# A change to a kernel

A Trainium2 kernel in raw Bass. Each change is traced through the code before it is run; then its result is given, and at the end why.

## The inputs

From the reference program:

~~~python
kernel_name = 'mk_perceiver_d1_seqx_r8_b6b185'
~~~

The reference program's inputs, by name, type and shape:

~~~text
x: float32 [16, 32, 512]
ctx_4096: float32 [16, 512, 512]
L0_xattn_W_lin1: float32 [64, 256]
L0_xattn_b_lin1: float32 [64]
L0_xattn_W_lin2: float32 [64, 256]
L0_xattn_b_lin2: float32 [64]
L0_xattn_W_conv1: float32 [32, 64]
L0_xattn_W_conv2: float32 [64, 64]
L0_xattn_W_conv3: float32 [32, 128]
L0_attn_norm_w: float32 [512]
L0_attn_in_proj_w: float32 [18560, 512]
L0_attn_conv_w: float32 [10240, 4]
L0_attn_conv_b: float32 [10240]
L0_attn_dt_bias: float32 [128]
L0_attn_A_log: float32 [128]
L0_attn_Dp: float32 [128]
L0_attn_gnorm_w: float32 [8192]
L0_attn_out_proj_w: float32 [512, 8192]
L0_ffn_w1q: float32 [1376, 128]
L0_ffn_a1: float32 [2, 512]
L0_ffn_b1: float32 [1376, 2]
L0_ffn_w3q: float32 [1376, 128]
L0_ffn_a3: float32 [2, 512]
L0_ffn_b3: float32 [1376, 2]
L0_ffn_w2q: float32 [512, 344]
L0_ffn_a2: float32 [2, 1376]
L0_ffn_b2: float32 [512, 2]
~~~

## The kernel

This version passes the check below. Parts that the changes do not touch are left out, as marked.

~~~python
from contextlib import ExitStack
import concourse.bass as bass
from concourse import mybir
F32 = mybir.dt.float32
F16 = mybir.dt.float16
BF16 = mybir.dt.bfloat16
I32 = mybir.dt.int32
ALU = mybir.AluOpType
ACT = mybir.ActivationFunctionType
X = mybir.AxisListType.X
B, S, D = 16, 32, 512
N = D
C = S
NT = N // 128
M = 4
K = 10
HALF = K // 2
BITS = 10
LEAD = HALF
PTS = 3
SUBS = 15
GROUPS = 12
GP = PTS * SUBS
PADN = GP * GROUPS
NSUB = (N - LEAD) // PTS + 2
GC = 32 * SUBS
RES = 3
RUNS = (0, 0, LEAD), (LEAD + 1, LEAD, N)
EXT = (LEAD + 1) * K + N + HALF - 1
# ... lines 30 to 33 left out
TOK = B * S
TT = TOK // 128
DT = D // 128
# ... lines 37 to 65 left out
def chain(eng, sem):
    count = [0]
    def link(ins):
        count[0] += 1
        ins.then_inc(sem, 1)
        eng.wait_ge(sem, count[0])
        return ins
    return link
def norm_and_keys(nc, io, scratch, mv_key, st_key, keys_in, weights, latn, fixed):
    with ExitStack() as ctx:
# ... lines 76 to 78 left out
        def sem(name):
            used.append(ctx.enter_context(nc.semaphore(name)))
            return used[-1]
# ... lines 82 to 94 left out
        P64 = B * N // 128
        A = sb("A", [128, 4, 3, P64], I32)
# ... lines 97 to 118 left out
        q_out = sem("q_out")
# ... lines 120 to 134 left out
        def load_keys(eng, m):
            for r in range(2):
                row = scratch["pk"][m, 2 * r:2 * r + 2, :].rearrange("(r h) (b n) -> r (h b) n", h=2, b=B)
                for tile, at in ((mv_key, 32 * m + r), (st_key, 32 * m + 2 + r)):
                    eng.dma_start(tile[at:at + 1, :, :, 0:N].rearrange("r h b n -> r (h b) n"), row).then_inc(keys_in, 16)
        @block.sync
        def _(sp):
# ... lines 142 to 149 left out
            sp.dma_start(scratch["q"], ci[:, :]).then_inc(q_out, 16)
            sp.wait_ge(q_out, 16)
# ... lines 152 to 199 left out
        def _(dve):
# ... lines 201 to 207 left out
            link(v.tensor_tensor(d, cmax, cmin, ALU.subtract))
# ... lines 209 to 211 left out
            for whole, high, low in ((d, dh, dl), (s, sh, sl)):
                link(v.tensor_scalar(high.bitcast(I32), whole.bitcast(I32), -4096, None, ALU.bitwise_and))
                link(v.tensor_tensor(low, whole, high, ALU.subtract))
            link(v.tensor_tensor(t0, sh, dh, ALU.mult))
            link(v.tensor_scalar(e, t0, -1.0, 1023.0, ALU.mult, ALU.add))
            for a, b in ((sh, dl), (sl, dh), (sl, dl)):
                link(v.tensor_tensor(t1, a, b, ALU.mult))
                link(v.tensor_tensor(e, e, t1, ALU.subtract))
            link(v.tensor_tensor(t1, e, r, ALU.mult))
            link(v.tensor_tensor(s, s, t1, ALU.add))
            link(v.tensor_scalar(cv[:, :], co[:, :], cmin, s, ALU.subtract, ALU.mult))
# ... lines 223 to 225 left out
            link(v.tensor_tensor(cf[:, :], cf[:, :], cg[:, :], ALU.subtract))
# ... lines 227 to 236 left out
            for t in range(4):
                last = v.tensor_scalar(latn[:, t, :], lat[:, t, :], mv[:, t, 0:1], rstd[:, t:t + 1],
                                       ALU.subtract, ALU.mult)
# ... lines 240 to 272 left out
            flat = A[:, :, :, :].rearrange("p m k i -> p (m k i)")
            flat2 = A2[:, :, :, :].rearrange("p m k i -> p (m k i)")
            for shift, mask in ((16, 0x030000FF), (8, 0x0300F00F), (4, 0x030C30C3), (2, 0x09249249)):
                link(v.scalar_tensor_tensor(flat2, flat, shift, flat, ALU.logical_shift_left, ALU.bitwise_or))
                link(v.tensor_scalar(flat, flat2, mask, None, ALU.bitwise_and))
# ... lines 278 to 289 left out
            for l, W in enumerate(weights):
# ... lines 291 to 299 left out
                link(v.tensor_tensor(copies[:, C:2 * C], both[:, l, :], coarse[:, l, :], ALU.subtract))
# ... lines 301 to 307 left out
def ranks(nc, io, scratch, rank, mv_key, st_key, keys_in):
    with ExitStack() as ctx:
# ... lines 310 to 312 left out
        def sem(name):
            used.append(ctx.enter_context(nc.semaphore(name)))
            return used[-1]
        sign = sb("sign", [128, 4, N], F16)
        less = sb("less", [128, 4, N], F16)
        tally = sb("tally", [128, 2, B, NT])
# ... lines 319 to 327 left out
        def _(pe):
# ... lines 329 to 331 left out
            for b in range(B):
# ... lines 333 to 345 left out
        def _(dve):
            v = nc.vector
            with dve.Fori(0, B) as b:
                for t in range(NT):
                    for m in (1, 3):
                        dve.wait_ge(compared, b * (M * NT) + (t * M + m + 1))
                        dve.wait_ge(counted, b * (2 * NT) + (2 * t + m // 2 + 1))
                        v.tensor_scalar(less[:, (2 * t + m // 2) % 4, :], diff[:, t % 2, m, :], 0.0, 0.0, ALU.is_lt,
                                        ALU.add, accum_out=rank[:, bass.ds(b + m * B, 1), t]).then_inc(counted, 1)
            dve.wait_ge(signed, B * 2 * NT + 4)
            v.tensor_scalar(rank[:, :, :].rearrange("p (a c) t -> p a c t", a=2)[:, :, 0:B, :], tally[:, :, :, :],
                            -0.5, (N - 1) / 2.0, ALU.mult, ALU.add).then_inc(scaled, 1)
        @block.scalar
        def _(act):
            with act.Fori(0, B) as b:
# ... lines 361 to 364 left out
                        nc.scalar.activation(sign[:, (2 * t + m // 2) % 4, :], diff[:, t % 2, m, :], ACT.Sign,
                                             accum_out=tally[:, m // 2, bass.ds(b, 1), t]).then_inc(signed, 1)
def inverse_root(v, link, out, var, root, tmp):
    link(v.reciprocal(out, root))
    link(v.tensor_tensor(tmp, out, out, ALU.mult))
    link(v.tensor_tensor(tmp, tmp, var, ALU.mult))
    link(v.tensor_scalar(tmp, tmp, -0.5, 1.5, ALU.mult, ALU.add))
    return link(v.tensor_tensor(out, out, tmp, ALU.mult))
def split16(v, link, high, low, whole):
    link(v.tensor_copy(high, whole))
    return link(v.tensor_tensor(low, whole, high, ALU.subtract))
def steps(eng, step, T, U):
    for s in list(range(U)):
        step(s % U, lambda lag, s=s: (s - lag, (s - lag) // U) if 0 <= s - lag < T else None)
    with eng.Fori(1, T // U) as i:
        for k in range(U):
            step(k, lambda lag, k=k: (i * U + (k - lag), i + (k - lag) // U))
    for s in range(T, T + U):
        step(s % U, lambda lag, s=s: (s - lag, (s - lag) // U) if 0 <= s - lag < T else None)
def gather_windows(nc, io, scratch, layer, O, feats, runs, perm, rank, fixed):
    with ExitStack() as ctx:
        def sb(name, shape, dt=F32):
            return ctx.enter_context(nc.sbuf_tensor(name + layer, shape, dt))
        used = []
        def sem(name):
            used.append(ctx.enter_context(nc.semaphore(name + "_gw" + layer)))
            return used[-1]
        H2 = EXT // 2
        ident, rep, place = (fixed[name] for name in ("ident", "rep", "place"))
        fb = sb("fb", [32, 2, N])
        t16 = sb("t16", [128, 2, NT * C], F16)
        l16 = sb("l16", [128, 2, NT * C], F16)
        onehot = sb("onehot", [128, 2, M * NT, EXT], F16)
        apart = sb("apart", [128, 3, EXT], F16)
        minus_rank = sb("minus_rank", [128, M * B, NT])
        unit = sb("unit_g", [128, 1])
        ext = sb("ext", [128, 4, EXT])
        cen = sb("cen", [128, 4, PADN])
        cen16 = sb("cen16", [128, 4, PADN], F16)
        QT = sb("QT", [128, 4, GROUPS, GC], F16)
        ptok = ctx.enter_context(nc.psum_tensor("ptok" + layer, [128, 2, 512], F32))
        pcen = ctx.enter_context(nc.psum_tensor("pcen" + layer, [128, 2, 512], F32))
        pext = ctx.enter_context(nc.psum_tensor("pext" + layer, [128, 2, 2, 512], F32))
        zeroed = sem("zeroed")
        f_in = [sem("f_in0"), sem("f_in1")]
        f_used = sem("f_used")
        tokens_out = sem("tokens_out")
        t16_ready = sem("t16_ready")
        l16_ready = sem("l16_ready")
        hot_ready = sem("hot_ready")
        rank_turned = sem("rank_turned")
        apart_ready = sem("apart_ready")
        late_hot = sem("late_hot")
        gathered = sem("gathered")
# ... lines 419 to 424 stand in the diff
        LATE = M * NT - HOT
        SL = 128 // O
        QO = 16 * (M + 2)
        ZEROS = 6
        ctx.callback(clear, nc, used)
        block = ctx.enter_context(nc.Block())
        def rows(tile, k, at, *dims):
            one = tile[:, k, at:at + 1]
# ... lines 433 to 438 stand in the diff
            c16 = scratch["c16"].rearrange("(m c) (s a x) -> m s c a x", m=2, s=SL, x=PADN)
            a = bass.ds(r * (4 // SL) + k // SL, 1)
            eng.dma_start(c16[m, k % SL][:, a, :].rearrange("c a x -> c (a x)"),
                          cen16[m * C:(m + 1) * C, k, :]).then_inc(q_out[k], 16)
        def store_windows(eng, k, r, m):
            q16 = scratch["q16"].rearrange("(c m) (e a g s x) -> m e s c a g x", m=M, e=SL // 2, g=GROUPS, s=2, x=GC)
            a = bass.ds(r * (4 // SL) + k // SL, 1)
            eng.dma_start(q16[m, k % SL // 2, k % 2][:, a, :, :].rearrange("c a g x -> c (a g) x"),
                          QT[m * C:(m + 1) * C, k, :, :]).then_inc(q_out[k], 16)
        @block.sync
        def _(sp):
            def step(k, at):
                if at(0):
                    b, i = at(0)
                    sp.wait_ge(f_used, b + 1)
                    for s0, n0, n1 in runs:
                        sp.dma_start(fb[:, k % 2, n0:n1], feats[k * C:(k + 1) * C, bass.ds(i, 1), s0:s0 + n1 - n0]
                                     .rearrange("c b n -> c (b n)")).then_inc(f_in[k % 2], 16)
                if at(2):
                    (b, r), k2 = at(2), (k - 2) % 4
                    sp.wait_ge(cen_ready, b + 3)
                    for m in range(2):
                        store_centre(sp, k2, r, m)
                if at(3):
                    (b, r), k3 = at(3), (k - 3) % 4
                    sp.wait_ge(q_v, b * QV + 5 * QV)
                    for m in range(M // 2 if late(b) else M):
                        store_windows(sp, k3, r, m)
            steps(sp, step, B, 4)
            for k in range(4):
                sp.wait_ge(q_out[k], QO * (B // 4) + QO)
        @block.gpsimd
        def _(pool):
            for tile in (cen, cen16):
                nc.gpsimd.memset(tile[:, :, LEAD:LEAD + 1], 0.0).then_inc(zeroed, 1)
                nc.gpsimd.memset(tile[:, :, N + 1:PADN], 0.0).then_inc(zeroed, 1)
            turns = QT[:, :, :, :].rearrange("p k g x -> p k (g x)").rearrange("p k (w x) -> p k w x", x=32 * RES)
            nc.gpsimd.memset(turns[:, :, :, PTS * K * RES:], 0.0).then_inc(zeroed, 1)
            nc.gpsimd.memset(turns[:, :, NSUB // RES:, 0:PTS * K * RES], 0.0).then_inc(zeroed, 1)
# ... lines 478 to 483 stand in the diff
            v.memset(unit[:, :], 1.0).then_inc(rank_turned, 1)
            v.tensor_scalar(minus_rank[:, :, :], rank[:, :, :], -1.0, None, ALU.mult).then_inc(rank_turned, 1)
            dve.sem_inc(l16_ready, 2)
            dve.sem_inc(q_v, 4 * QV)
            def step(k, at):
                if at(0):
                    (b, _), h = at(0), k % 2
                    dve.wait_ge(gathered, b + 1)
                    if not first(b):
                        dve.wait_ge(t16_ready, b + 1)
                        v.tensor_tensor(l16[:, h, :], ptok[:, h, 0:NT * C], t16[:, h, :],
                                        ALU.subtract).then_inc(l16_ready, 1)
                    for mt in range(HOT):
                        if first(b) and mt == HOT // 2:
                            dve.wait_ge(t16_ready, b + 1)
                            v.tensor_tensor(l16[:, h, :], ptok[:, h, 0:NT * C], t16[:, h, :],
                                            ALU.subtract).then_inc(l16_ready, 1)
                        v.tensor_scalar(onehot[:, h, mt, :], place[:, :],
                                        rank[:, bass.ds(b + perm[mt // NT] * B, 1), mt % NT], None,
                                        ALU.is_equal).then_inc(hot_ready, 1)
                if at(1):
                    (b, i), k = at(1), (k - 1) % 4
                    dve.wait_ge(zeroed, ZEROS)
                    dve.wait_ge(ext_ready, b + 3)
# ... lines 508 to 519 stand in the diff
                                    rows(cen, k, 0, (1, PTS), (0, K), (PTS, 2)), ALU.subtract).then_inc(q_v, 1)
            steps(dve, step, B, 4)
        @block.tensor
        def _(pe):
            pe.sem_inc(f_used, 2)
            pe.sem_inc(gathered, 2)
            def step(k, at):
                if at(0):
                    (b, i), h = at(0), k % 2
                    pe.wait_ge(f_in[h], (i * 32 + 16 * (k // 2 + 1)) * len(runs))
                    pe.wait_ge(l16_ready, b + 1)
                    pe.wait_ge(cen_ready, b + 1)
                    for t in range(NT):
                        last = nc.tensor.matmul(ptok[:, h, t * C:(t + 1) * C], fb[:, h, t * 128:(t + 1) * 128],
                                                ident[:, :], start=True, stop=True)
                    last.then_inc(tokens_out, 1)
                    nc.tensor.matmul(pcen[:, h, 0:N], rep[:, :], fb[:, h, :], start=True, stop=True).then_inc(f_used, 1)
                if at(1):
                    (b, _), k = at(1), (k - 1) % 4
                    h = k % 2
                    pe.wait_ge(l16_ready, b + 3)
                    pe.wait_ge(hot_ready, b * HOT + HOT)
                    pe.wait_ge(late_hot, b * LATE + LATE)
                    pe.wait_ge(ext_ready, b + 1)
                    for e in range(2):
                        for n in range(2 * NT):
                            half, t = (t16, l16)[n // NT], n % NT
                            for m in range(M):
                                last = nc.tensor.matmul(pext[m * C:(m + 1) * C, h, e, 0:H2],
                                                        half[:, h, t * C:(t + 1) * C],
                                                        onehot[:, h, m * NT + t, e * H2:(e + 1) * H2],
                                                        start=n == 0, stop=n == 2 * NT - 1)
                    last.then_inc(gathered, 1)
            steps(pe, step, B, 4)
        @block.scalar
        def _(act):
            act.sem_inc(cen_ready, 2)
            act.sem_inc(ext_ready, 2)
            act.wait_ge(zeroed, ZEROS)
            act.wait_ge(rank_turned, 2)
            def distance(b, j):
                mt = HOT + j
                nc.scalar.activation(apart[:, j % 3, :], place[:, :], ACT.Abs,
                                     bias=minus_rank[:, bass.ds(b + perm[mt // NT] * B, 1), mt % NT])\
                    .then_inc(apart_ready, 1)
            def hots(b, h, j0, j1):
                if j0 == 0:
                    distance(b, 0)
                for j in range(j0, j1):
                    if j + 1 < LATE:
                        act.wait_ge(late_hot, b * LATE + max(j - 1, 0))
                        distance(b, j + 1)
                    act.wait_ge(apart_ready, b * LATE + (j + 1))
                    nc.scalar.activation(onehot[:, h, HOT + j, :], apart[:, j % 3, :], ACT.Relu, scale=-1.0,
                                         bias=unit[:, :]).then_inc(late_hot, 1)
            def step(k, at):
                if at(0):
# ... lines 577 to 582 left out
                    nc.scalar.activation(t16[:, h, :], ptok[:, h, 0:NT * C], ACT.Copy).then_inc(t16_ready, 1)
# ... lines 584 to 586 left out
                if at(1):
                    (b, _), k1 = at(1), (k - 1) % 4
                    act.wait_ge(gathered, b + 3)
                    act.wait_ge(q_v, b * QV + QV)
                    nc.scalar.activation(ext[:, k1, :].rearrange("p (e x) -> p e x", e=2), pext[:, k1 % 2, :, 0:H2],
                                         ACT.Copy).then_inc(ext_ready, 1)
                if at(0):
# ... lines 594 to 596 left out
                    act.wait_ge(q_out[k], i * QO + QO)
                    act.wait_ge(q_v, b * QV + QV)
                    for s0, n0, n1 in RUNS:
                        nc.scalar.activation(cen16[:, k, s0:s0 + n1 - n0], pcen[:, h, n0:n1], ACT.Copy)
                        last = nc.scalar.activation(cen[:, k, s0:s0 + n1 - n0], pcen[:, h, n0:n1], ACT.Copy)
                    last.then_inc(cen_ready, 1)
                if at(3) and late(at(3)[0]):
                    (b, r), k3 = at(3), (k - 3) % 4
                    act.wait_ge(q_v, b * QV + 5 * QV)
                    for m in range(M // 2, M):
                        store_windows(act, k3, r, m)
            steps(act, step, B, 4)
def window_attention(nc, io, scratch, layer, O, W, hmax, stat):
    T = B * GROUPS
# ... lines 611 to 616 left out
    BW = 32 * SEG
    PB = 512 // BW
    NBK = -(-SUBS // PB)
    with ExitStack() as ctx:
# ... lines 621 to 625 left out
        def sem(name):
            used.append(ctx.enter_context(nc.semaphore(name + "_wa" + layer)))
            return used[-1]
        maskL = sb("maskL", [128, 128], F16)
        maskR = sb("maskR", [128, GC], F16)
        QX = sb("QX", [128, NQ, SUBS // RES, 4, 32 * RES], F16)
# ... lines 632 to 639 left out
        A = sb("Ap", [128, ND, GC])
        AT = sb("AT", [128, NA, GC])
        Vs = sb("Vs", [128, RV, SUBS * O])
        Hs = sb("Hs", [128, 2, SUBS * PTS * K])
        junk = sb("junk", [128, 2, SUBS * PTS * K])
# ... lines 645 to 672 left out
        def blocks(p, at, width):
            flat = pQ[:, p, :, 0:PB * BW].rearrange("p c (s x) -> p c s x", x=BW)[:, :, :, at:at + width]
            if PB * BW < 512 or SUBS % PB == 0:
                return flat
# ... lines 677 to 681 left out
        def wide(k, c):
            return QM[:, k, c, :].rearrange("p (w x r) -> p w x r", x=32, r=RES)
        def column(c):
            return W["neigh_hi"][:, 32 * c - 32:32 * c].unsqueeze(1).unsqueeze(3).to_broadcast([128, SUBS // RES, 32, RES])
        def valid(tile):
            return tile.rearrange("p (s x) -> p s x", x=32)[:, :, 0:PTS * K]
        @block.sync
        def _(sp):
            q16 = scratch["q16"].rearrange("p (e q s x) -> p e q s x", e=SL // 2, s=2, x=GC)
            c16 = scratch["c16"].rearrange("p (s q x) -> p s q x", s=SL, x=GP)
            def step(k, at):
                if at(0) and k % 2 == 0:
# ... lines 694 to 699 left out
                    for h in range(4):
                        sp.dma_start(QX[32 * h:32 * h + 32, kq:kq + 2, :, h, :].rearrange("p g w x -> p (g w) x"),
                                     src[32 * h:32 * h + 32, :, :].rearrange("p g (w x) -> p (g w) x", w=SUBS // RES))\
                            .then_inc(q_in[kq // 2], 16)
                if at(4) and k % 2 == 0:
                    (t, r), k = at(4), (k - 4) % U
                    if isinstance(t, int) and t == 0:
# ... lines 707 to 713 left out
        def _(pe):
# ... lines 715 to 717 left out
            def scores(k, at):
                if at(0):
                    t, r = at(0)
                    p, kq = k % 2, k % NQ
                    if isinstance(t, int) and t < NQ:
                        pe.wait_ge(wide_ready if t < NQ // 2 else wide_late, (t % (NQ // 2) + 1) * (SEG - 1))
                    qx = [QX[:, kq, u // RES, :, :].rearrange("p h (x r) -> p (h x) r", r=RES)[:, :, u % RES] for u in range(SUBS)]
                    qm = [QM[:, kq, :, :].rearrange("p c (w x r) -> p c w x r", x=32, r=RES)[:, :, u // RES, :, u % RES]
# ... lines 726 to 741 left out
            def mix(k, at):
                if at(5) and (k - 5) % SL == SL - 1:
# ... lines 744 to 750 left out
                    for slot, half in strips:
                        at0 = slot * O + 32 * half
                        out = pH[at0:at0 + 32, p, 0:GC].rearrange("p (s x) -> p s x", x=32)[:, :, 0:PTS * K]\
                            .rearrange("p s (n j) -> p s n j", n=PTS)
                        ctr = CT[:, first + slot, :].rearrange("p (s n) -> p s n", n=PTS).unsqueeze(3)\
                            .to_broadcast([128, SUBS, PTS, K])
# ... lines 757 to 759 left out
                    for u in range(SUBS):
                        for slot, half in strips:
                            at0 = slot * O + 32 * half
                            last = nc.tensor.matmul(pH[at0:at0 + 32, p, 32 * u:32 * u + PTS * K],
                                                    Vs[:, first + slot, u * O + 32 * half:u * O + 32 * half + 32],
                                                    AT[:, (first + slot) % NA, 32 * u:32 * u + PTS * K],
# ... lines 766 to 772 left out
        def _(dve):
# ... lines 774 to 783 left out
            def step(k, at):
# ... lines 785 to 802 left out
                if at(6) and (k - 6) % SL == SL - 1:
# ... lines 804 to 807 left out
                    v.tensor_reduce(hmax[:, bass.ds(q * GP, GP)],
                                    Hs[:, p, :].rearrange("p (n j) -> p n j", j=K), X, ALU.max).then_inc(hmax_done, 1)
            steps(dve, step, T, U)
        @block.gpsimd
        def _(pool):
# ... lines 813 to 820 left out
            def step(k, at):
                if at(1):
# ... lines 823 to 825 left out
                    nc.gpsimd.tensor_tensor(valid(Dm[:, p, :]), valid(Sc[:, p, :]),
                                            mx[:, p, :].unsqueeze(2).to_broadcast([128, SUBS, PTS * K]),
                                            ALU.subtract).then_inc(shifted, 1)
                if at(3):
# ... lines 830 to 832 left out
                    nc.gpsimd.tensor_tensor(valid(A[:, p, :]), valid(E[:, p, :]),
                                            R[:, p, :].unsqueeze(2).to_broadcast([128, SUBS, PTS * K]),
# ... lines 835 to 837 left out
        def _(act):
            act.dma_start(maskL[:, :], io["maskL"]).then_inc(const_in, 16)
            act.dma_start(maskR[:, :], io["maskR"]).then_inc(const_in, 16)
            for k in range(NQ // 2, NQ):
                for c in range(1, SEG):
                    nc.scalar.activation(wide(k, c), column(c), ACT.Copy).then_inc(wide_late, 1)
# ... lines 844 to 848 left out
            def step(k, at):
                if at(1):
# ... lines 851 to 853 left out
                    nc.scalar.activation(like(Sc[:, (k - 1) % ND, :], 32, PTS * K), blocks(p, 0, PTS * K), ACT.Copy)\
                        .then_inc(scores_out, 1)
                if at(1):
# ... lines 857 to 859 left out
                    nc.scalar.activation(like(Vs[:, kv % RV, :], O, O), blocks(p, 32, O), ACT.Copy).then_inc(vs_ready, 1)
                if at(6) and (k - 6) % SL == SL - 1:
                    (t, r), k6 = at(6), (k - 6) % U
                    q, p = pack(r, k6), k6 // SL % 2
                    rows = pH[:, p, 0:GC].rearrange("p (s x) -> p s x", x=32)[:, :, 0:PTS * K]
                    act.wait_ge(mixed, q + 1 + RV // SL)
                    act.wait_ge(hmax_done, q + 1)
                    nc.scalar.activation(Hs[:, p, :].rearrange("p (s x) -> p s x", x=PTS * K), rows, ACT.Copy,
# ... lines 868 to 881 left out
def instance_scales(v, link, dve, A, W, stat, part, mean, var, root, scale, shift, tmp, var_ready, root_ready):
    amax, bias = W["amax"][:, :], W["bias"][:, :]
    link(v.tensor_reduce(part[:, :, :], stat[:, :, :].rearrange("p a (b g) -> p a b g", g=GROUPS), X, ALU.add))
    link(v.tensor_scalar(part[:, :, :], part[:, :, :], 1.0 / (N * K), None, ALU.mult))
    link(v.tensor_tensor(tmp[:, :], part[:, 0, :], part[:, 0, :], ALU.mult))
    link(v.tensor_tensor(var[:, :], part[:, 1, :], tmp[:, :], ALU.subtract))
# ... lines 888 to 895 left out
def instance_norm(nc, io, scratch, layer, O, W, hmax, stat, w, latn):
    A = B * O // 128
    with ExitStack() as ctx:
# ... lines 899 to 901 left out
        def sem(name):
            used.append(ctx.enter_context(nc.semaphore(name + "_in" + layer)))
            return used[-1]
# ... lines 905 to 937 left out
        def _(act):
# ... lines 939 to 945 left out
            for q in range(TT):
                act.wait_ge(joined, q + 1)
                nc.scalar.activation(latn[:, q, :], ph[:, q, :], ACT.Copy).then_inc(kept, 1)
# ... lines 949 to 965 left out
def join_features(nc, io, w, kept, f2, W, stat, x1, row):
    A = B * 2 * C // 128
# ... lines 968 to 972 left out
        def sem(name):
            used.append(ctx.enter_context(nc.semaphore(name)))
            return used[-1]
# ... lines 976 to 1090 left out
def cross_attention(nc, io, scratch, x1, row):
    with ExitStack() as ctx:
        def sb(name, shape, dt=F32):
            return ctx.enter_context(nc.sbuf_tensor(name, shape, dt))
        rank = sb("rank", [128, M * B, NT])
# ... lines 1096 to 1105 left out
        with ExitStack() as kctx:
            mv_key, st_key = (kctx.enter_context(nc.sbuf_tensor(n, [128, 2, B, N + 2], F16)) for n in ("mv_key", "st_key"))
# ... lines 1108 to 1119 left out
def row_norm(nc, v, link, act_sqrt, src, dst, st, mv, tmp):
# ... lines 1121 to 1126 left out
    for t in range(TT):
        link(v.tensor_scalar(dst[:, t, :], src[:, t, :], mv[:, t, 0:1], rstd[:, t:t + 1],
                             ALU.subtract, ALU.mult))
def mamba_prepare(nc, io, scratch, P):
    NB = 2 * GR
    LATE = TAPS - 1
    with ExitStack() as ctx:
# ... lines 1134 to 1136 left out
        def sem(name):
            used.append(ctx.enter_context(nc.semaphore(name)))
            return used[-1]
# ... lines 1140 to 1142 left out
        x1 = P["acc"]
        xin = sb("xin", [128, TT, D])
        hn = sb("hn", [128, TT, D])
        row = P["row"]
        nw = sb("nw", [128, DT])
        wdt = sb("wdt", [128, DT, 128])
# ... lines 1149 to 1154 left out
        W = sb("W_s", [128, 4, DT, 128])
        W16 = sb("W16_s", [128, 4, 2, DT, 128], F16)
        taps = sb("taps_s", [128, NB * 5])
        cv = sb("cv_s", [128, 2, B, S])
# ... lines 1159 to 1167 left out
        hT_ready = sem("hT_ready")
        h_high = sem("h_high")
# ... lines 1170 to 1176 left out
        ln_ready = sem("ln_ready")
        dta_ready = sem("dta_ready")
        dta_turned = sem("dta_turned")
        parts_ready = sem("parts_ready")
        seg_ready = sem("seg_ready")
        decay_ready = sem("decay_ready")
        w_high = sem("w_high_s")
        w_split = sem("w_split_s")
        projected = sem("projected_s")
        tapped = sem("tapped_s")
        conved = sem("conved_s")
        silued = sem("silued_s")
        cb_ready = sem("cb_ready")
        cb_masked = sem("cb_masked")
        v_chain = sem("v_chain_p")
        ctx.callback(clear, nc, used)
        block = ctx.enter_context(nc.Block())
        def channel(t):
            return t // 2 + GR * (t % 2)
        @block.sync
        def _(sp):
            def weights(t):
                sp.dma_start(W[:, t % 4, :, :], io["in_proj"][2 * CT_ + channel(t)]).then_inc(t_in[t % 4], 16)
            sp.dma_start(ident[:, :], io["ident"]).then_inc(i_in, 16)
            for dst, src in ((nw[:, :], io["norm_w"]), (P["conv"][:, :], io["conv"]),
                             (wdt[:, :, :], io["in_proj"][2 * CT_ + 2 * GR]), (hp[:, :], io["head_par"])):
                sp.dma_start(dst, src).then_inc(w_in, 16)
            for t in range(4):
                weights(t)
            sp.dma_start(causal[:, :], io["causal"]).then_inc(l_in, 16)
            sp.dma_start(later[:, :, :], io["later"].bitcast(BF16)).then_inc(l_in, 16)
            for t in range(4, NB):
                sp.wait_ge(w_split, t - 3)
                weights(t)
        @block.scalar
        def _(act):
            def high(t):
                act.wait_ge(t_in[t % 4], 16 * (t // 4 + 1))
                if t >= 4:
                    act.wait_ge(projected, t - 3)
                nc.scalar.activation(W16[:, t % 4, 0, :, :], W[:, t % 4, :, :], ACT.Copy, scale=2.0 ** 10)\
                    .then_inc(w_high, 1)
            def tap(t):
                act.wait_ge(projected, t + 1)
                if t >= 2:
                    act.wait_ge(silued, t - 1)
                c = channel(t) * 5
                nc.scalar.activation(cv[:, t % 2, :, :].rearrange("p b s -> p (b s)"), pr[:, t % 4, :], ACT.Identity,
                                     scale=taps[:, c + LATE:c + TAPS],
                                     bias=P["conv"][:, CT_ * 5 + c + TAPS:CT_ * 5 + c + TAPS + 1]).then_inc(tapped, 1)
            def silu(t):
                act.wait_ge(conved, LATE * (t + 1))
                if t >= 4:
# ... lines 1230 to 1242 stand in the diff
            nc.scalar.activation(sp_[:, 2, :], sp_[:, 1, :], ACT.Exp, scale=-1.0).then_inc(exp_ready, 1)
            act.wait_ge(taps_ready, 1)
            tap(0)
            act.wait_ge(one_ready, 1)
            nc.scalar.activation(sp_[:, 4, :], sp_[:, 3, :], ACT.Ln).then_inc(ln_ready, 1)
            high(4)
            for t in range(NB):
                if t + 1 < NB:
                    tap(t + 1)
                if t + 5 < NB:
                    high(t + 5)
                silu(t)
            for i in range(0, S, 2):
                act.wait_ge(seg_ready, i + 2)
                nc.scalar.activation(P["decay"][:, :, :, i:i + 2].rearrange("p q h i -> p i (q h)"),
                                     pr[:, i % 4:i % 4 + 2, :], ACT.Exp).then_inc(decay_ready, 2)
        @block.vector
        def _(dve):
            v = nc.vector
            link = chain(dve, v_chain)
            def low(t):
                dve.wait_ge(w_high, t + 1)
                v.scalar_tensor_tensor(W16[:, t % 4, 1, :, :], W[:, t % 4, :, :], 2.0 ** 10, W16[:, t % 4, 0, :, :],
                                       ALU.mult, ALU.subtract).then_inc(w_split, 1)
            def conv(t):
                dve.wait_ge(tapped, t + 1)
                raw = pr[:, t % 4, :].rearrange("p (b s) -> p b s", b=B)
                c = channel(t) * 5 + LATE
                for d in range(1, TAPS):
                    if d > 1:
                        dve.wait_ge(conved, t * LATE + d - 1)
                    late = cv[:, t % 2, :, d:]
                    v.scalar_tensor_tensor(late, raw[:, :, 0:S - d], taps[:, c - d:c - d + 1], late,
                                           ALU.mult, ALU.add).then_inc(conved, 1)
            def mask(g):
                dve.wait_ge(l_in, 32)
                dve.wait_ge(cb_ready, g + 1)
                v.tensor_tensor(P["cb"][:, g, :, :], pt[:, 2 + g % 2, :].rearrange("p (q i) -> p q i", q=TT),
                                causal[:, :].unsqueeze(1).to_broadcast([128, TT, 128]), ALU.mult)\
                    .then_inc(cb_masked, 1)
            for t in range(TT):
                last = v.tensor_scalar(hn[:, t, :], x1[:, t, :], row[:, 0, t:t + 1], row[:, 2, t:t + 1],
                                       ALU.subtract, ALU.mult)
            last.then_inc(hn_ready, 1)
            dve.wait_ge(w_in, 16 * 4)
            v.tensor_scalar(taps[:, :], P["conv"][:, CT_ * 5:], 2.0 ** -10, None, ALU.mult).then_inc(taps_ready, 1)
            for d in range(DT):
                dve.wait_ge(turned, d + 1)
                v.tensor_scalar(P["hT"][:, d, :], pt[:, d, :], nw[:, d:d + 1], None, ALU.mult).then_inc(hT_ready, 1)
            for d in range(DT):
                dve.wait_ge(h_high, d + 1)
                v.tensor_tensor(P["h16"][:, 1, d, :], P["hT"][:, d, :], P["h16"][:, 0, d, :],
                                ALU.subtract).then_inc(h_split, 1)
# ... lines 1296 to 1305 left out
            for t in range(TT):
                link(v.tensor_scalar(xin[:, t, :], x1[:, t, :], row[:, 0, t:t + 1], row[:, 1, t:t + 1],
                                     ALU.subtract, ALU.mult))
# ... lines 1309 to 1319 left out
            for t in range(2, NB):
# ... lines 1321 to 1331 left out
                if t == 9:
                    dve.wait_ge(dta_turned, 1)
                    link(v.tensor_copy(P["dt"][:, :, :].rearrange("p q h -> p (q h)"), pt[:, 0, :]))
                    link(v.tensor_copy(parts[:, 0, :], pt[:, 1, :]))
                    link(v.tensor_tensor(rest[:, 0, :], pt[:, 1, :], parts[:, 0, :], ALU.subtract))
                if t == 11:
                    link(v.tensor_copy(parts[:, 1, :], rest[:, 0, :]))
                    link(v.tensor_tensor(rest[:, 1, :], rest[:, 0, :], parts[:, 1, :], ALU.subtract))
# ... lines 1340 to 1346 left out
        def _(pe):
# ... lines 1348 to 1358 left out
            for d in range(DT):
# ... lines 1360 to 1364 left out
            for d in range(DT):
                pe.wait_ge(hT_ready, d + 1)
                last = nc.tensor.matmul(pr[:, 3, :], wdt[:, d, :], P["hT"][:, d, :], start=d == 0, stop=d == DT - 1)
            last.then_inc(dt_raw, 1)
            for t in range(NB):
                if t == 0:
                    pe.wait_ge(h_split, DT)
# ... lines 1372 to 1376 left out
                for d in range(DT):
                    for a, b in ((0, 0), (0, 1), (1, 0)):
                        last = nc.tensor.matmul(pr[:, t % 4, :], W16[:, t % 4, a, d, :], P["h16"][:, b, d, :],
                                                start=d + a + b == 0, stop=d == DT - 1 and a == 1)
# ... lines 1381 to 1402 left out
def mamba_mix(nc, io, scratch, P):
    T, U = CT_, TPG
    LATE = TAPS - 1
    with ExitStack() as ctx:
# ... lines 1407 to 1411 left out
        def sem(name):
            used.append(ctx.enter_context(nc.semaphore(name)))
            return used[-1]
# ... lines 1415 to 1418 left out
        Wg = sb("Wg", [128, 2, DT, 128])
        Wh = sb("Wh", [128, 2, DT, 128])
        W16 = sb("W16", [128, 2, 4, 2, DT, 128], F16)
        h16 = P["h16"]
        Wo = sb("Wo", [128, 2, D])
        taps = sb("taps_m", [128, CT_ * 5])
        cv = sb("cv_m", [128, 2, B, S])
# ... lines 1426 to 1481 left out
        def _(sp):
            def step(k, at):
                if at(0):
                    t, r = at(0)
                    if isinstance(t, int) and t == 1:
# ... lines 1487 to 1500 left out
        def _(pe):
# ... lines 1502 to 1505 left out
            def project(out, i, quarter):
                for d in range(DT):
                    for a, b in ((0, 0), (0, 1), (1, 0)):
                        last = nc.tensor.matmul(out, W16[:, i, quarter, a, d, :], h16[:, b, d, :],
                                                start=d + a + b == 0, stop=d == DT - 1 and a == 1)
                return last
            def step(k, at):
# ... lines 1513 to 1536 left out
                if at(1):
                    (t, r), k1 = at(1), (k - 1) % U
                    if isinstance(t, int) and t == 0:
# ... lines 1540 to 1542 left out
                    if k1 == 2 and not (isinstance(r, int) and r == 0):
# ... lines 1544 to 1566 left out
        def _(act):
# ... lines 1568 to 1571 left out
            def step(k, at):
                if at(0):
                    t, r = at(0)
                    if isinstance(t, int) and t == 0:
# ... lines 1576 to 1579 left out
                if at(3):
# ... lines 1581 to 1583 left out
                    nc.scalar.activation(Wo16[:, k3 % 2, 0, :], Wo[:, k3 % 2, :], ACT.Copy,
                                         scale=2.0 ** 10).then_inc(wo_high, 1)
                    act.wait_ge(yg_ready, t + 5)
                    nc.scalar.activation(yw[:, k3 % 2, 0, :], yg[:, k3 % 2, :], ACT.Copy,
# ... lines 1588 to 1594 left out
                if at(0):
# ... lines 1596 to 1598 left out
                    nc.scalar.activation(cv[:, k % 2, :, :].rearrange("p b s -> p (b s)"), pX[:, :], ACT.Identity,
                                         scale=taps[:, bass.ds(t * 5 + TAPS - 1, 1)],
                                         bias=P["conv"][:, bass.ds(t * 5 + TAPS, 1)]).then_inc(tapped, 1)
# ... lines 1602 to 1605 left out
            def split_step(k, at):
                if at(0):
                    t, r = at(0)
                    for i, raw, raw_in, used_mm in ((0, Wg, g_in, gate_mm), (1, Wh, h_in, hid_mm)):
                        act.wait_ge(raw_in[k % 2], loads(k, r))
                        act.wait_ge(used_mm, t + 1)
                        nc.scalar.activation(W16[:, i, k % 4, 0, :, :], raw[:, k % 2, :, :], ACT.Copy,
# ... lines 1613 to 1616 left out
        def _(dve):
            v = nc.vector
            v.tensor_scalar(taps[:, :], P["conv"][:, 0:CT_ * 5], 2.0 ** -10, None, ALU.mult).then_inc(zeroed, 1)
# ... lines 1620 to 1630 left out
            def step(k, at):
# ... lines 1632 to 1642 left out
                if at(4) and (k - 4) % U == U - 1:
# ... lines 1644 to 1663 left out
                    for q in range(TT):
                        v.scalar_tensor_tensor(P["acc"][:, q, :], pO[:, q, :], rms[:, 2, q:q + 1], P["acc"][:, q, :],
                                               ALU.mult, ALU.add).then_inc(folded, 1)
                if at(1):
# ... lines 1668 to 1670 left out
                    v.tensor_tensor(hc[:, k1 % 2, :, :, :],
                                    pT[:, :].rearrange("p (q h x) -> p q h x", q=TT, h=2),
                                    P["dt"][:, :, bass.ds(t * 2, 2)].unsqueeze(3).to_broadcast([128, TT, 2, HD]),
                                    ALU.mult).then_inc(hc_ready, 1)
                if at(3):
                    (t, r), k3 = at(3), (k - 3) % U
                    dve.wait_ge(yw_high, t + 3)
                    v.scalar_tensor_tensor(yw[:, k3 % 2, 1, :], yg[:, k3 % 2, :], chan[:, 1, bass.ds(t, 1)],
                                           yw[:, k3 % 2, 0, :], ALU.mult, ALU.subtract).then_inc(yw_ready, 1)
                    dve.wait_ge(wo_high, t + 1)
                    v.scalar_tensor_tensor(Wo16[:, k3 % 2, 1, :], Wo[:, k3 % 2, :], 2.0 ** 10,
                                           Wo16[:, k3 % 2, 0, :], ALU.mult, ALU.subtract).then_inc(wo_split, 1)
                if at(0):
                    t, r = at(0)
                    dve.wait_ge(tapped, t + 1)
                    raw = pX[:, :].rearrange("p (b s) -> p b s", b=B)
# ... lines 1687 to 1692 left out
            def split_step(k, at):
                if at(1):
                    (t, _), k1 = at(1), (k - 1) % U
                    if isinstance(t, int) and t == 1:
# ... lines 1697 to 1699 left out
                    for i, raw in ((0, Wg), (1, Wh)):
                        dve.wait_ge(w_high, t * 2 + i + 1)
                        v.scalar_tensor_tensor(W16[:, i, k1 % 4, 1, :, :], raw[:, k1 % 2, :, :], 2.0 ** 10,
                                               W16[:, i, k1 % 4, 0, :, :], ALU.mult, ALU.subtract).then_inc(w_split, 1)
# ... lines 1704 to 1706 left out
        def _(pool):
# ... lines 1708 to 1710 left out
            def step(k, at):
                if at(1):
                    (t, r), k1 = at(1), (k - 1) % U
                    pool.wait_ge(mixed, t + 1)
                    for h in range(2):
                        nc.gpsimd.tensor_tensor(
                            MT[:, k1 % 2, h, :, :].rearrange("p q (b i) -> p q b i", b=4),
                            P["cb"][:, bass.ds(r, 1), :, :].rearrange("p g q (b i) -> p (g q) b i", b=4),
                            P["decay"][:, :, bass.ds(t * 2 + h, 1), :].to_broadcast([128, TT, 4, S]),
                            ALU.mult).then_inc(mt_ready, 1)
                if at(3):
                    (t, r), k3 = at(3), (k - 3) % U
                    pool.wait_ge(sq_ready, t + 3)
                    if k3 == 0:
                        if not (isinstance(r, int) and r == 0):
# ... lines 1726 to 1733 left out
def feed_forward(nc, io, scratch, P, out):
    with ExitStack() as ctx:
# ... lines 1736 to 1738 left out
        def sem(name):
            used.append(ctx.enter_context(nc.semaphore(name)))
            return used[-1]
        HT = 4 * FR
        LR = 38
# ... lines 1744 to 1749 left out
        a13 = sb("a13", [128, DT, LR])
# ... lines 1751 to 1753 left out
        rows = sb("rows_f", [LR, 4])
# ... lines 1755 to 1757 left out
        x2 = P["acc"]
# ... lines 1759 to 1762 left out
        xT = sb("xT_f", [128, DT, TOK])
# ... lines 1764 to 1821 left out
        def _(sp):
# ... lines 1823 to 1826 left out
            sp.dma_start(rows[:, :], io["rows"]).then_inc(b_in, 16)
# ... lines 1828 to 1837 left out
        def _(act):
# ... lines 1839 to 1841 left out
            nc.scalar.activation(W16[:, 0, 0, :], w13[:, 0, :], ACT.Copy, scale=UP).then_inc(w_high, 1)
            nc.scalar.activation(W16[:, 1, 0, :], w13[:, 1, :], ACT.Copy, scale=UP).then_inc(w_high, 1)
            act.wait_ge(b_in, 32)
            nc.scalar.activation(bh[:, :], b13[:, :], ACT.Copy, scale=UP).then_inc(b_high, 1)
            act.wait_ge(xf_ready, 1)
            nc.scalar.activation(X16[:, 0, :], xf[:, :], ACT.Copy).then_inc(x_high, 1)
            act.wait_ge(w2_in, 48)
            nc.scalar.activation(A2[:, :, 0:2], a2[:, :, :], ACT.Copy, scale=UP).then_inc(w2_high, 1)
            nc.scalar.activation(W2[:, 0, :, :], w2[:, :, :], ACT.Copy, scale=UP).then_inc(w2_high, 1)
            for n in range(HT):
# ... lines 1852 to 1858 left out
                nc.scalar.activation(u16[:, n % 2, 0, :], u_of(n), ACT.Copy).then_inc(u_high, 1)
                if n % 4 == 3 and n >= 4:
                    act.wait_ge(uf_ready, 3 * (n // 4))
                    nc.scalar.activation(uf16[:, 0, n // 4 - 1, :], uf[:, n // 4 - 1, :], ACT.Copy).then_inc(uf_high, 1)
            act.wait_ge(uf_ready, 3 * FR)
            nc.scalar.activation(uf16[:, 0, FR - 1, :], uf[:, FR - 1, :], ACT.Copy).then_inc(uf_high, 1)
        @block.vector
        def _(dve):
# ... lines 1867 to 1873 left out
            for d in range(DT):
                dve.wait_ge(turned, d + 1)
                v.tensor_copy(xT[:, d, :], turned_to(d)).then_inc(xT_ready, 1)
                if d:
                    dve.wait_ge(xT_ready, d + 1)
                    last = v.tensor_tensor(xf[:, :], xT[:, 0, :] if d == 1 else xf[:, :], xT[:, d, :], ALU.add)
                    if d < DT - 1:
                        link(last)
            last.then_inc(xf_ready, 1)
            def low(i):
                dve.wait_ge(w_high, i + 1)
                v.scalar_tensor_tensor(W16[:, i, 1, :], w13[:, i, :], UP, W16[:, i, 0, :],
                                       ALU.mult, ALU.subtract).then_inc(w_split, 1)
            low(0)
            dve.wait_ge(x_high, 1)
            v.tensor_tensor(X16[:, 1, :], xf[:, :], X16[:, 0, :], ALU.subtract).then_inc(x_split, 1)
# ... lines 1890 to 1893 left out
            link(v.tensor_scalar(lh[:, 1, :], L16[:, :], rows[:, 1:2], None, ALU.mult))
            v.scalar_tensor_tensor(L16[:, :], lh[:, 0, :], rows[:, 0:1], lh[:, 1, :], ALU.mult, ALU.add)\
                .then_inc(la_ready, 1)
            dve.wait_ge(b_high, 1)
            link(v.tensor_scalar(bh[:, :], bh[:, :], rows[:, 3:4], None, ALU.mult))
            v.scalar_tensor_tensor(B16[:, :], b13[:, :], rows[:, 2:3], bh[:, :], ALU.mult, ALU.add).then_inc(b_split, 1)
            dve.wait_ge(w2_high, 2)
            v.scalar_tensor_tensor(A2[:, :, 2:4], a2[:, :, :], UP, A2[:, :, 0:2], ALU.mult, ALU.subtract)\
                .then_inc(a2_split, 1)
            for n in range(HT):
# ... lines 1904 to 1913 left out
                v.tensor_tensor(u16[:, n % 2, 1, :], u_of(n), u16[:, n % 2, 0, :], ALU.subtract).then_inc(u_split, 1)
                if n == 5:
                    v.scalar_tensor_tensor(W2[:, 1, :, :], w2[:, :, :], UP, W2[:, 0, :, :], ALU.mult, ALU.subtract)\
                        .then_inc(w2_split, 1)
                if n % 4 == 3 and n >= 4:
                    r = n // 4 - 1
                    dve.wait_ge(uf_high, r + 1)
                    v.tensor_tensor(uf16[:, 1, r, :], uf[:, r, :], uf16[:, 0, r, :], ALU.subtract).then_inc(uf_split, 1)
            dve.wait_ge(uf_high, FR)
            v.tensor_tensor(uf16[:, 1, FR - 1, :], uf[:, FR - 1, :], uf16[:, 0, FR - 1, :], ALU.subtract)\
# ... lines 1924 to 1943 left out
        def _(pe):
            pe.wait_ge(i_in, 16)
            pe.wait_ge(xn_ready, 1)
            for d in range(DT):
# ... lines 1948 to 1952 left out
            pe.wait_ge(xT_ready, DT)
            for d in range(DT):
                last = nc.tensor.matmul(pl[0:LR, :], a13[:, d, :], xT[:, d, :], start=d == 0, stop=d == DT - 1)
# ... lines 1956 to 2001 left out
def program(nc, io, scratch, out):
    with ExitStack() as ctx:
        def sb(name, shape):
            return ctx.enter_context(nc.sbuf_tensor(name, shape, F32))
        P = {"acc": sb("acc", [128, TT, D]), "row": sb("row", [128, 3, TT])}
        cross_attention(nc, io, scratch, P["acc"], P["row"])
        with ExitStack() as mctx:
            def msb(name, shape, dt=F32):
                return mctx.enter_context(nc.sbuf_tensor(name, shape, dt))
            P["hT"] = msb("hT", [128, DT, TOK])
            P["h16"] = msb("h16", [128, 2, DT, TOK], F16)
            P["dt"] = msb("dt_tok", [128, TT, HEADS])
            P["decay"] = msb("decay", [128, TT, HEADS, S])
            P["cb"] = msb("cb", [128, GR, TT, 128])
            P["conv"] = msb("conv", [128, (CT_ + 2 * GR) * 5])
            mamba_prepare(nc, io, scratch, P)
            mamba_mix(nc, io, scratch, P)
        feed_forward(nc, io, scratch, P, out)
def constants():
    import numpy as np
    c = {}
    c["idx"] = ((np.arange(B * N) % N).reshape(128, -1) / 512.0).astype(np.float16)
    unit = np.repeat(np.array([32.0, 2.0 ** -10], np.float16), B)[None, None, :, None]
# ... lines 2025 to 2028 left out
    lead = np.where(e < LEAD * K, np.minimum(e % K, e // K + LEAD), -1)
    place = np.where(e < (LEAD + 1) * K, lead, np.minimum(e - (LEAD + 1) * K, N - 1))
# ... lines 2031 to 2040 left out
    c["rows"] = np.stack([mid, 1 - 2.0 * mid, 1024.0 * low, 1 - 2.0 * low], 1).astype(np.float32)
    c["maskL"] = np.array([[1024.0 * (i % 32 // K == n) * (n < PTS) for i in range(128)] for n in range(128)], np.float16)
    c["maskR"] = np.tile(np.array([-1024.0 * (x // K != n) * (n < PTS) for n in range(128)], np.float16), (1, SUBS))
    return c
def kernel(**inputs):
# ... lines 2046 to 2050 left out
    arrays = {
        "x": a["x"].reshape(B * S, D),
        "coords": a["ctx_4096"][:, :3, :].transpose(1, 0, 2).reshape(3 * B, N),
# ... lines 2054 to 2068 left out
    arrays["in_proj"] = w.reshape(-1, 128, DT, 128).transpose(0, 3, 2, 1)
    arrays["out_proj"] = a["L0_attn_out_proj_w"].T.reshape(CT_, 128, D)
    arrays["norm_w"] = a["L0_attn_norm_w"].reshape(DT, 128).T
# ... lines 2072 to 2084 left out
    arrays["a13"] = np.concatenate([a["L0_ffn_a1"]] * 3 + [gap] + [a["L0_ffn_a3"]] * 3)\
        .reshape(38, DT, 128).transpose(2, 1, 0)
# ... lines 2087 to 2094 left out
    out = nc.dram_tensor("out_0_dram", (B, S, D), F32, kind="ExternalOutput").ap()
    def dram(name, shape, dt=F32):
        return nc.dram_tensor("scratch_" + name, shape, dt).ap()
    scratch = {"q": dram("q", (48, N), I32), "f0": dram("f0", (B * C, N)),
               "pk": dram("pk", (M, 4, B * N), F16)}
    scratch.update({"q16": dram("q16", (128, B * GROUPS * GC), F16),
                    "c16": dram("c16", (2 * C, B * PADN), F16),
                    "f1": dram("f1", (128, B // 4, PADN))})
# ... lines 2103 to 2105 left out
~~~

## The check

Each version is built for the chip and then run in the instruction-level simulator with its race detector on. The run must end, and the outputs must be finite and agree with the reference within bounds. A version can fail by a data race, a semaphore race, a deadlock, NaN or inf, wrong values, a read of memory that it has not written, or a refusal by the build. The simulator fills memory that was never written with NaN and refuses most reads of bytes that still belong to an earlier tile.

## Change 1, to the kernel above

~~~diff
--- before.py
+++ after.py
@@ -419,6 +419,7 @@
         ext_ready = sem("ext_ready")
         cen_ready = sem("cen_ready")
         q_v = sem("q_v")
+        q_pool = sem("q_pool")
         q_out = [sem(f"q_out{k}") for k in range(4)]
         QV = PTS + 1
         HOT = 10
@@ -433,6 +434,15 @@
             return bass.AP(one.tensor, one.offset, [one.ap[0]] + [list(d) for d in dims])
         def first(b):
             return isinstance(b, int) and b == 0
+        def final(b):
+            return isinstance(b, int) and b == B - 1
+        def differ(eng, k, n):
+            flat = QT[:, k, :, :].rearrange("p g x -> p (g x)").rearrange("p (w x r) -> p w x r", x=32, r=RES)
+            W3 = NSUB // RES
+            return eng.tensor_tensor(flat[:, 0:W3, n * K:(n + 1) * K, :],
+                              rows(ext, k, LEAD * K + HALF - 1 + n, (PTS * RES, W3), (1, K), (PTS, RES)),
+                              rows(cen, k, n, (PTS * RES, W3), (0, K), (PTS, RES)),
+                              ALU.subtract)
         def late(b):
             return isinstance(b, int) and b >= B - 2
         def store_centre(eng, k, r, m):
@@ -478,6 +488,10 @@
             pool.wait_ge(zeroed, ZEROS)
             for k in range(4):
                 pool.sem_inc(q_out[k], QO)
+            pool.wait_ge(ext_ready, B + 2)
+            pool.wait_ge(cen_ready, B + 2)
+            pool.wait_ge(q_out[(B - 1) % 4], (B // 4) * QO)
+            differ(nc.gpsimd, (B - 1) % 4, PTS - 1).then_inc(q_pool, 1)
         @block.vector
         def _(dve):
             v = nc.vector
@@ -508,12 +522,12 @@
                     dve.wait_ge(cen_ready, b + 3)
                     dve.wait_ge(q_out[k], i * QO + QO)
                     flat = QT[:, k, :, :].rearrange("p g x -> p (g x)").rearrange("p (w x r) -> p w x r", x=32, r=RES)
-                    W3 = NSUB // RES
-                    for n in range(PTS):
-                        v.tensor_tensor(flat[:, 0:W3, n * K:(n + 1) * K, :],
-                                        rows(ext, k, LEAD * K + HALF - 1 + n, (PTS * RES, W3), (1, K), (PTS, RES)),
-                                        rows(cen, k, n, (PTS * RES, W3), (0, K), (PTS, RES)),
-                                        ALU.subtract).then_inc(q_v, 1)
+                    for n in range(PTS - 1 if final(b) else PTS):
+                        differ(v, k, n).then_inc(q_v, 1)
+                    if final(b):
+                        dve.wait_ge(q_pool, 1)
+                        dve.wait_ge(q_v, b * QV + 5 * QV - 2)
+                        dve.sem_inc(q_v, 1)
                     dve.wait_ge(q_v, b * QV + 5 * QV - 1)
                     v.tensor_tensor(flat[:, 0, 0:PTS * K, 0:2].rearrange("p (n j) r -> p n j r", n=PTS),
                                     rows(ext, k, 0, (K, PTS), (1, K), (K * PTS, 2)),
@@ -1230,13 +1244,13 @@
                     act.wait_ge(cb_ready, t // 2 - 1)
                 nc.scalar.activation(BC[:, t % 4, :], cv[:, t % 2, :, :].rearrange("p b s -> p (b s)"), ACT.Silu)\
                     .then_inc(silued, 1)
+            for d in range(DT):
+                act.wait_ge(hT_ready, d + 1)
+                nc.scalar.activation(P["h16"][:, 0, d, :], P["hT"][:, d, :], ACT.Copy).then_inc(h_high, 1)
             high(0)
             high(1)
             act.wait_ge(w_in, 16 * 4)
             nc.scalar.activation(aneg[:, :], hp[:, 1:2], ACT.Exp)
-            for d in range(DT):
-                act.wait_ge(hT_ready, d + 1)
-                nc.scalar.activation(P["h16"][:, 0, d, :], P["hT"][:, d, :], ACT.Copy).then_inc(h_high, 1)
             high(2)
             high(3)
             act.wait_ge(z_ready, 1)
~~~

### Trace

1. The hunks, in order.
 - Hunk 1 adds the semaphore `q_pool` to `gather_windows`.
 - Hunk 2 adds `final(b)` (an int equal to B-1 = 15) and `differ(eng, k, n)`, which holds the old subtract into `QT` from `ext` and `cen`.
 - Hunk 3 makes the Pool engine wait on `ext_ready`, `cen_ready` and `q_out[3]`, then run `differ` for slot 3, n = 2, incrementing `q_pool`.
 - Hunk 4 makes the Vector engine skip n = 2 when b = 15, wait on `q_pool` and `q_v`, and add the missing 1 to `q_v` by `sem_inc`.
 - Hunk 5 moves the `h16` high copies in `mamba_prepare` ahead of `high(0)`, `high(1)` and `aneg`.

2. Names and lifetime. `sem("q_pool")` goes through the local `sem`, so the name carries `"_gw" + layer` and the handle lands in `used`, the list given to `ctx.callback(clear, nc, used)`. About twenty semaphores are open in this function, against the 256 on the core, of which some are reserved. `differ` uses `QT`, `ext`, `cen` and `rows`, all bound above its calls. `W3` leaves the Vector step; the remaining code there uses only `flat`, which is still assigned.

3. When is `final(b)` true? `steps` runs s = 0..3 with ints, a loop i = 1..3 with symbolic b, and s = 16..19 with ints. At lag 1, the loop's last trip (i = 3, k = 3) is b = 14, and s = 16 gives (15, 3) with k = (0-1)%4 = 3. So `final` fires exactly once, with the int 15, and its slot 3 equals Pool's `(B - 1) % 4`.

4. Values of `q_v`. `dve.sem_inc(q_v, 4 * QV)` gives 16. Each b adds PTS + 1 = 4, so b = 0 ends at 20, b = 7 at 48 and b = 14 at 76. For b = 15 the two Vector subtracts bring 78. The new wait is 15*4 + 20 - 2 = 78, the `sem_inc` gives 79, the old wait is 60 + 20 - 1 = 79, and the last op gives 80. The stores wait for `b * QV + 5 * QV` = 80. Every count agrees.

5. Can the sequencer's `sem_inc` run ahead of work still in flight? A sequencer increment is no completion signal for earlier engine work, as the Trainium skill's PSUM page says of a trailing nop. Here `dve.wait_ge(q_v, b * QV + 5 * QV - 2)` first requires the two subtracts' own completion increments, and `dve.wait_ge(q_pool, 1)` requires Pool's. The 79 therefore stands for all three writes. Other waits on `q_v` are at most 64 in the Scalar engine's copies, and 76 or 80 at the stores. No threshold of 77 to 79 is used elsewhere, and the value 80 comes only from the last op.

6. Are Pool's inputs ready? `ext_ready` starts at 2 and gains one per b, so 18 = B + 2 means b = 15 is copied; the Vector engine's own wait is b + 3 = 18. `cen_ready` likewise reaches 18 after b = 15. Slot 3 of `ext` and `cen` has no later writer, since b = 15 is the last item. The memset pads of `cen` are Pool's own, and `pool.wait_ge(zeroed, ZEROS)` stands before.

7. Is slot 3 of `QT` free when Pool writes? Its previous content is b = 11, read by the window stores. `QO` is 16*6 = 96, and `q_out[3]` starts at 96 and gains 96 a round. After rounds 0, 1, 2 it is 384 = (B//4)*QO, Pool's threshold. Could round 3's centre stores fill the count while an old window store is still moving? Those stores follow `cen_ready` 18, and the Scalar engine writes `cen16` for b = 15 only after `act.wait_ge(q_out[k], i * QO + QO)` = 384. So 384 was complete before any round 3 increment. Pool waits for `cen_ready` 18 first in any case.

8. Two engines now write slot 3 together. NSUB = 507//3 + 2 = 171, so W3 = 57 of 5760/96 = 60 turns. Within each turn of 96 elements n = 0, 1, 2 take elements 0–29, 30–59 and 60–89. Vector covers 0–59 and Pool 60–89, so the bytes are disjoint. Both only read `ext` and `cen`. The final Vector op writes turn 0, x 0..29, which overlaps Pool's x 20..29; `dve.wait_ge(q_pool, 1)` stands ahead of it. Pool's earlier memsets cover other elements and are waited for through `zeroed`.

9. Do the stores see Pool's bytes? The sync and scalar queues wait for 80, which the last Vector op posts after the `q_pool` wait; the order passes through. No separate wait on Pool is needed.

10. Legality and bounds of Pool's instruction. All operands are SBUF: float32 in, float16 out, a partition dim and three free dims, all on partitions 0..127. For n = 2 the `ext` start is 50 + 4 + 2 = 56, and the farthest element is 56 + 504 + 9 + 6 = 575, with EXT = 60 + 512 + 4 = 576. For `cen` it is 2 + 504 + 6 = 512 below PADN = 540; 512 holds data, because RUNS shifts the tail by one. The GPSIMD page allows elementwise work there, each core on its own partitions. No wait cycle forms: Pool waits on Scalar's counts and old stores, none of which needs `q_pool`. Port sharing with Vector only delays.

11. Hunk 5: can the moved copies block themselves? They wait for `hT_ready`, posted by Vector after `hn`, `w_in` and `turned`. In the printed lines Vector needs no `w_high` before that: `hn`, `taps`, then the `hT` loop. `w_in` comes from sync transfers issued before any wait. Tensor's transposes feed `turned`; the waits just before them are left out, and their printed inputs (`hn`, `ident`) do not come from `high`. After `hT`, Vector waits on `h_high`, now posted earlier. `high(0)` and `high(1)` need only `t_in`.

12. What did the old order protect? `aneg` has no increment of its own, and formerly preceded the `h_high` increments. A reader ordered only by `h_high` would now race. Its reader is in left-out lines. Printed increments still after `aneg` include `high(2)`, `exp_ready` and `ln_ready`. `high(0)` to `high(3)` keep their order, so `w_high` counts keep their meaning, and `h16` still waits per d on `hT_ready`.

13. Weighing. No printed line leaves a fault. The riskiest new access is Pool's write of `QT` slot 3 beside Vector, closed by `dve.wait_ge(q_pool, 1)` before the overlapping op and by the `q_v` count of 80 before the stores. A small doubt remains over the unprinted reader of `aneg`. The forecast is that the version passes.

Verdict before the run: it passes the check (chance of passing: 88 in 100).

### Result

The version passed the check.

## Why change 1 passed

A near version failed with a semaphore race:

~~~text
SemaphoreRace: Pool (I-1956) increments semaphore 137:q_v_gw1 from 76 to 77 and is not ordered after DVE (I-2424)'s wait for it >= 75, which can be met by DVE (I-2418) (incremented it to 73), DVE (I-2419) (incremented it to 74), DVE (I-2420) (incremented it to 75) and also by DVE (I-2418) (incremented it to 73), DVE (I-2419) (incremented it to 74) and this update: on hardware the wait may pass after either.
~~~

From that version to this one:

~~~diff
--- before.py
+++ after.py
@@ -420,4 +420,5 @@
         cen_ready = sem("cen_ready")
         q_v = sem("q_v")
+        q_pool = sem("q_pool")
         q_out = [sem(f"q_out{k}") for k in range(4)]
         QV = PTS + 1
@@ -439,8 +440,8 @@
             flat = QT[:, k, :, :].rearrange("p g x -> p (g x)").rearrange("p (w x r) -> p w x r", x=32, r=RES)
             W3 = NSUB // RES
-            eng.tensor_tensor(flat[:, 0:W3, n * K:(n + 1) * K, :],
+            return eng.tensor_tensor(flat[:, 0:W3, n * K:(n + 1) * K, :],
                               rows(ext, k, LEAD * K + HALF - 1 + n, (PTS * RES, W3), (1, K), (PTS, RES)),
                               rows(cen, k, n, (PTS * RES, W3), (0, K), (PTS, RES)),
-                              ALU.subtract).then_inc(q_v, 1)
+                              ALU.subtract)
         def late(b):
             return isinstance(b, int) and b >= B - 2
@@ -491,5 +492,5 @@
             pool.wait_ge(cen_ready, B + 2)
             pool.wait_ge(q_out[(B - 1) % 4], (B // 4) * QO)
-            differ(nc.gpsimd, (B - 1) % 4, PTS - 1)
+            differ(nc.gpsimd, (B - 1) % 4, PTS - 1).then_inc(q_pool, 1)
         @block.vector
         def _(dve):
@@ -523,5 +524,9 @@
                     flat = QT[:, k, :, :].rearrange("p g x -> p (g x)").rearrange("p (w x r) -> p w x r", x=32, r=RES)
                     for n in range(PTS - 1 if final(b) else PTS):
-                        differ(v, k, n)
+                        differ(v, k, n).then_inc(q_v, 1)
+                    if final(b):
+                        dve.wait_ge(q_pool, 1)
+                        dve.wait_ge(q_v, b * QV + 5 * QV - 2)
+                        dve.sem_inc(q_v, 1)
                     dve.wait_ge(q_v, b * QV + 5 * QV - 1)
                     v.tensor_tensor(flat[:, 0, 0:PTS * K, 0:2].rearrange("p (n j) r -> p n j r", n=PTS),
~~~

The easiest place to break was the count on `q_v`. Apart from `zeroed`, raised by Pool's own memsets, Pool's subtract for b = 15 is held only by `ext_ready` 18, `cen_ready` 18 and `q_out[3]` 384. The Scalar copies behind those counts wait for `q_v` no higher than 64, so nothing holds Pool until Vector has finished b = 14.

In the near version `differ` carried `.then_inc(q_v, 1)` for both engines. Vector's wait at b = 14 is `b * QV + 5 * QV - 1` = 75, meant for its own third subtract. The message says Pool's update could stand in for the increment to 75, so the wait could pass on either. The rule that decides this: an increment that a wait did not count, and that could stand in for one it counted, must be ordered after that wait or after the increments that the wait counted, and Pool's was ordered after neither.

Here `differ` returns the instruction and Pool posts `.then_inc(q_pool, 1)`, a semaphore with one producer and one wait. Every `q_v` increment is now Vector's. At b = 15 `dve.wait_ge(q_pool, 1)` and the wait for 78 precede `dve.sem_inc(q_v, 1)`, which makes 79. So 79 follows all three writes, and the last op, overlapping Pool's elements in turn 0, makes the 80 that the stores need.

On a chip. No chip run of this version is shown, and a pass in the simulator leaves that open.

The trace in hindsight. Steps 4 and 5 decided it: `q_v` has only Vector increments, and 78, 79, 80 come in order. Step 5 is false in one place: "and 76 or 80 at the stores". The sync stores wait at `b * QV + 5 * QV` for every b, so 20, 24, up to 80. Its list of other waits also omits Vector's own 19, 23, up to 75, and 75 is the wait in the near version's message. The conclusion stands, since 77 to 79 are used only at b = 15. Steps 11 and 12 rested partly on left-out lines: the waits before the transposes and the reader of `aneg`. The pass settles both for the simulator.

To carry over. When one item of a loop's work moves to another engine, check whether that engine's increment could meet an earlier item's wait on the shared count. A separate semaphore, waited for together with the owner's own earlier increments before the owner adds the missing count by `sem_inc`, keeps each threshold tied to its own producers.
